# A change to a kernel

A Trainium2 kernel in raw Bass. Each change is traced through the code before it is run; then its result is given, and at the end why.

## The inputs

The reference program's inputs, by name, type and shape:

~~~text
x: float32 [2048, 512]
src: int32 [67584]
dst: int32 [67584]
edge_attr_16: float32 [67584, 16]
edge_weight: float32 [67584]
L0_gnn_Wq: float32 [512, 512]
L0_gnn_bq: float32 [512]
L0_gnn_Wk: float32 [512, 512]
L0_gnn_bk: float32 [512]
L0_gnn_Wv: float32 [512, 512]
L0_gnn_bv: float32 [512]
L0_gnn_Wo: float32 [512, 512]
L0_gnn_bo: float32 [512]
L0_gnn_We: float32 [16, 8]
L0_gnn_be: float32 [8]
L1_gnn_W1: float32 [512, 512]
L1_gnn_b1: float32 [512]
L1_gnn_W2: float32 [512, 512]
L1_gnn_b2: float32 [512]
L1_gnn_W3: float32 [512, 512]
L1_gnn_b3: float32 [512]
L2_gnn_W: float32 [512, 512]
L2_gnn_b: float32 [512]
L3_gnn_weight: float32 [512, 512]
~~~

## The kernel

This version passes the check below. Parts that the changes do not touch are left out, as marked.

~~~python
from contextlib import ExitStack
import numpy as np
import concourse.bass as bass
from concourse import mybir
from concourse.alu_op_type import AluOpType as ALU
F32, F32R, BF16, F16 = mybir.dt.float32, mybir.dt.float32r, mybir.dt.bfloat16, mybir.dt.float16
I32, U32 = mybir.dt.int32, mybir.dt.uint32
ACT = mybir.ActivationFunctionType
AX = mybir.AxisListType
P = 128
N = 2048
D = 512
E = 67584
ED = 16
H = 8
HD = D // H
GN = 64
NT = N // P
KT = D // P
NGRAPH = N // GN
PARTS = 3
WHALF = P // 2
HGRAPH = NGRAPH // 2
NUNIT = N // 2
GTILES = NUNIT // P
CPT = GN // GTILES
BATCH = HGRAPH
NBATCH = P // BATCH
EPP = E // P
FIELDS = 3 + H
# ... lines 31 to 37 left out
    def of(self, instruction, by=1):
        instruction.then_inc(self.sem, by)
        self.value += by
        return self, self.value
def wait(engine, *marks):
    for mark in marks:
        if mark is None:
            continue
        if isinstance(mark, list):
            wait(engine, *mark)
            continue
        signals, value = mark
        if signals.seen.get(id(engine), 0) < value:
            engine.wait_ge(signals.sem, value)
            signals.seen[id(engine)] = value
def make_constants(nc, keep):
    pool = nc.gpsimd
    made = Signals(nc, "constants")
    a = made.of(pool.memset(keep["ident"][:], 0.0))
    wait(pool, a)
    a = made.of(pool.affine_select(out=keep["ident"][:], in_=keep["ident"][:], compare_op=ALU.not_equal, fill=1.0, base=0,
                                   pattern=[[-1, P]], channel_multiplier=1))
    exact = {"allow_small_or_imprecise_dtypes": True}
    for half in range(2):
        rows = slice(half * WHALF, (half + 1) * WHALF)
        wait(pool, a)
        a = made.of(pool.iota(keep["d0"][rows], pattern=[[1, CPT], [GN, HGRAPH]], base=half * HGRAPH * GN, channel_multiplier=0, **exact))
        wait(pool, a)
        a = made.of(pool.iota(keep["iota_cnt"][rows], pattern=[[1, CCOLS], [0, BATCH]], base=-half * NT, channel_multiplier=0, **exact))
    wait(pool, a)
    keep["constants"] = made.of(pool.iota(keep["iota_rep"][:], pattern=[[1, P], [0, BATCH]], base=0, channel_multiplier=0, **exact))
def scales_from_moments(nc, by_dve, by_act, moments, rstd, shift):
    dve, act = nc.vector, nc.scalar
    wait(dve, (by_dve, by_dve.value))
    mark = by_dve.of(dve.tensor_scalar(rstd[:], moments[:, :, 1], LN_EPS, None, ALU.add))
    wait(act, mark)
    mark = by_act.of(act.sqrt(rstd[:], rstd[:]))
    wait(dve, mark)
    mark = by_dve.of(dve.reciprocal(rstd[:], rstd[:]))
    wait(dve, mark)
    return by_dve.of(dve.scalar_tensor_tensor(shift[:], moments[:, :, 0], -1.0, rstd[:], ALU.mult, ALU.mult))
def edge_prep(nc, io, keep):
    pe, dve, act, pool, sp = nc.tensor, nc.vector, nc.scalar, nc.gpsimd, nc.sync
    by_pe, by_dve, by_act, by_pool = (Signals(nc, f"prep_{x}") for x in ("pe", "dve", "act", "pool"))
    with ExitStack() as mem:
        sb = lambda *a: mem.enter_context(nc.sbuf_tensor(*a))
        ps = lambda *a: mem.enter_context(nc.psum_tensor(*a))
        attr = sb("attr", [P, EPP * ED], F32)
        rec = sb("rec", [P, EPP, FIELDS], F32)
        src_i = sb("src_i", [P, EPP], I32)
        dst_i = sb("dst_i", [P, EPP], I32)
        dst_next = sb("dst_next", [P, EPP], I32)
        step_f = sb("step_f", [P, EPP], F32)
        graph_i = sb("graph_i", [P, EPP], I32)
        class_i = sb("class_i", [P, EPP], I32)
        graph_key = sb("graph_key", [P, EPP], BF16)
        class_key = sb("class_key", [P, EPP], BF16)
        ew = sb("ew", [P, EPP], F32)
# ... lines 96 to 98 left out
        iota_hist = sb("iota_hist", [P, GN, 66], BF16)
        graph_hot = sb("graph_hot", [P, 2, NGRAPH, 66], BF16)
        class_hot = sb("class_hot", [P, 2, GN, 66], BF16)
        pad = sb("pad", [1, WHALF * FIELDS], F32)
        small = sb("small", [P, 1024], F32)
        small_i = sb("small_i", [P, 160], I32)
        x_part = sb("x_part", [P, 2, 4, D], F32)
        stats = sb("stats0", [P, 8 * NT], F32)
        turn_ps = ps("turn_ps", [P, 2, 512], F32)
        eb_ps = ps("eb_ps", [P, 2, 512], F32)
        hist_ps = ps("hist_ps", [P, 512], F32)
        misc_ps = ps("misc_ps", [P, 512], F32)
        in_src, in_dst, in_attr, in_w, in_we = (Signals(nc, f"in_{x}") for x in ("src", "dst", "attr", "w", "we"))
        got_dst = in_dst.of(sp.dma_start(dst_i[:], io["dst"].rearrange("(p j) -> p j", p=P)), 16)
        last = P - 1
# ... lines 114 to 120 left out
        got_we = in_we.of(sp.dma_start(be_row[:], io["L0_gnn_be"].unsqueeze(0).to_broadcast([P, H])), 16)
        got_attr = in_attr.of(act.dma_start(attr[:], io["edge_attr_16"].rearrange("(p j) f -> p (j f)", p=P)), 16)
# ... lines 123 to 125 left out
        in_next.of(sp.dma_start(dst_next[0:last, :], io["dst"][1:1 + last * EPP].rearrange("(p j) -> p j", p=last)), 16)
        got_next = in_next.of(sp.dma_start(dst_next[last:P, 0:EPP - 1], io["dst"][1 + last * EPP:E].unsqueeze(0)), 16)
        x_view = io["x"].rearrange("(t p) d -> p t d", p=P)
        in_x = [Signals(nc, f"in_x_stats{i}") for i in range(2)]
# ... lines 130 to 137 stand in the diff
        turned_free, eb_free, attr_t_free = [None, None], [None, None], [None, None]
        turned = {}
        rec_view = io["rec_dram"][0:E, :].rearrange("(p j) f -> p j f", p=P)
        def turn_attr(i0):
            s = i0 // per % 2
# ... lines 143 to 149 stand in the diff
            wait(act, t, attr_t_free[s])
            cols = slice(0, len(blocks) * P)
            turned_free[s] = turned[i0] = by_act.of(act.copy(attr_t[:, s, cols], turn_ps[:, s, cols]))
        def edge_bias(i0):
            n = min(8, nblk8 - i0)
            e = (i0 // 8) % 2
            if i0 == 0:
                turn_attr(0)
            wait(pe, got_we, eb_free[e])
            for j0 in range(i0, i0 + n, per):
# ... lines 160 to 162 left out
                for i in range(j0, min(j0 + per, nblk8)):
                    mm = pe.matmul(eb_ps[:, e, (i - i0) * 64:(i - i0 + 1) * 64], attr_t[:, s, (i - j0) * P:(i - j0 + 1) * P],
                                   we_diag[:].rearrange("p h e -> p (h e)"), start=True, stop=True)
                attr_t_free[s] = by_pe.of(mm)
            wait(dve, attr_t_free[s], got_we)
            eb = eb_ps[:, e, 0:n * 64].rearrange("p (b h e) -> p b e h", h=H, e=8)
            out = rec[:, i0 * 8:(i0 + n) * 8, 3:3 + H].rearrange("p (b e) h -> p b e h", e=8)
            eb_free[e] = by_dve.of(dve.tensor_tensor(out, eb, be_row[:].unsqueeze(1).unsqueeze(1).to_broadcast([P, n, 8, H]), ALU.add))
# ... lines 171 to 176 stand in the diff
        wait(dve, p_i)
# ... lines 178 to 192 stand in the diff
            used[c % 2] = by_pe.of(mm)
            if c == 2:
                wait(pool, got_src, got_w, got_dst)
                by_pool.of(pool.tensor_copy(rec[:, :, 0], src_i[:]))
# ... lines 197 to 202 left out
        def norm_part():
            i = parts_seen[0]
            parts_seen[0] += 1
            wait(dve, x_got[i])
            for t in range(4 * i, 4 * i + 4):
                mark = by_dve.of(dve.bn_stats(stats[:, 6 * t:6 * t + 6], x_part[:, i % 2, t % 4]))
            if i + 2 < NT // 4:
                wait(sp, mark)
                x_got.append(in_x[i % 2].of(sp.dma_start(x_part[:, i % 2], x_view[:, 4 * i + 8:4 * i + 12, :]), 16))
            wait(dve, mark)
            for t in range(4 * i, 4 * i + 4):
                by_dve.of(dve.bn_aggr(moments[:, t, :], stats[:, 6 * t:6 * t + 6]))
        def norm_scales():
            while parts_seen[0] < NT // 4:
                norm_part()
            scales_from_moments(nc, by_dve, by_act, moments, keep["rstd"], keep["shift"])
        cnt, ones, base, end, first = (small[0:NGRAPH, i * GN:(i + 1) * GN] for i in range(5))
        low = small[:, 6 * GN:6 * GN + NGRAPH]
# ... lines 221 to 227 stand in the diff
        a = by_dve.of(dve.tensor_reduce(row[0:NGRAPH], cnt, axis=AX.X, op=ALU.add))
        wait(pool, b)
        lowered = by_pool.of(pool.affine_select(out=low[0:NGRAPH], in_=low[0:NGRAPH], compare_op=ALU.is_gt, fill=0.0, base=0,
                                                pattern=[[1, NGRAPH]], channel_multiplier=-1))
        wait(pe, a, lowered)
        c0 = by_pe.of(pe.matmul(misc_ps[0:NGRAPH, 0:1], low[0:NGRAPH], row[0:NGRAPH], start=True, stop=True))
        wait(dve, c0)
        a = by_dve.of(dve.tensor_copy(base[:, 0:1], misc_ps[0:NGRAPH, 0:1]))
        wait(dve, a)
        a = by_dve.of(dve.tensor_tensor_scan(end, ones, cnt, base[:, 0:1], ALU.mult, ALU.add))
        wait(dve, a)
        a = by_dve.of(dve.tensor_tensor(first, end, cnt, ALU.subtract))
        wait(dve, a)
        a = by_dve.of(dve.tensor_scalar(span_i, cnt, float(WHALF - 1), None, ALU.add))
# ... lines 242 to 246 left out
        a = by_dve.of(dve.tensor_reduce(span_max[0:NGRAPH], span_i, axis=AX.X, op=ALU.max))
# ... lines 248 to 257 left out
        b = by_dve.of(dve.tensor_scalar(rounds, span_all, 1.0, -float(E // WHALF), ALU.max, ALU.add))
        wait(dve, a, b)
        a = by_dve.of(dve.tensor_tensor(rounds, rounds, flag, ALU.mult))
# ... lines 261 to 266 stand in the diff
        graph_of = small[0:NGRAPH, 11 * GN:11 * GN + 2 * P].rearrange("p (z n) -> p z n", z=2)
        m0 = by_pool.of(pool.memset(mask, 1.0))
        wait(pool, m0)
        m0 = by_pool.of(pool.affine_select(out=mask, in_=mask, compare_op=ALU.is_ge, fill=0.0, base=0,
                                           pattern=[[0, GTILES], [-HGRAPH, CPT]], channel_multiplier=1))
# ... lines 272 to 277 stand in the diff
        wait(pe, a, b)
        for z in range(2):
            mm = pe.matmul(misc_ps[:, 8 + z * GN:8 + (z + 1) * GN], graph_of[:, z], first, start=True, stop=True)
        spread = by_pe.of(mm)
        wait(dve, spread, masked)
        for z in range(2):
            a = by_dve.of(dve.tensor_tensor(chosen, misc_ps[:, 8 + z * GN:8 + (z + 1) * GN], mask, ALU.mult))
            wait(dve, a)
            a = by_dve.of(dve.tensor_reduce(start_at[:, :, z:z + 1], chosen.rearrange("p (t c) -> p t c", t=GTILES), axis=AX.X, op=ALU.add))
# ... lines 287 to 297 stand in the diff
def build_matrices(nc, io, keep):
    pool = nc.gpsimd
    with ExitStack() as mem:
        sb = lambda *a: mem.enter_context(nc.sbuf_tensor(*a))
        ps = lambda *a: mem.enter_context(nc.psum_tensor(*a))
        place = keep["x"][:].rearrange("p t d -> p (t d)").bitcast(BF16)
        n_src = 2 * P * BATCH
        room = {
            "gathered": sb("gathered", [P, 2, WHALF * FIELDS], F32),
# ... lines 307 to 320 left out
            "turn_ps": ps("turn2_ps", [P, 2, 512], F32),
# ... lines 322 to 326 left out
        first = {n: Signals(nc, f"first_{n}") for n in names}
# ... lines 328 to 330 left out
        build_round(nc, io, keep, room, first, True)
# ... lines 332 to 341 left out
def build_round(nc, io, keep, room, signals, first):
    pe, dve, act, pool, sp = nc.tensor, nc.vector, nc.scalar, nc.gpsimd, nc.sync
    ident, count, bias, starts = keep["ident"], keep["count"], keep["bias"], keep["starts"]
    by_pe, by_dve, by_act, by_pool = (signals[x] for x in ("pe", "dve", "act", "pool"))
# ... lines 346 to 349 left out
    w_slab, w_old, w_new, turn_ps, cnt_ps, w_ps, bias_ps = (
        room[x] for x in ("w_slab", "w_old", "w_new", "turn_ps", "cnt_ps", "w_ps", "bias_ps"))
    dlocal = fields[:, 1, :]
    a = by_dve.of(dve.tensor_scalar(idx_f[:], starts[:], float(E), float(FIELDS), ALU.min, ALU.mult))
    wait(dve, a)
    indexed = by_dve.of(dve.tensor_copy(idx[:], idx_f[:]))
    by_dve.of(dve.tensor_scalar(starts[:], starts[:], float(WHALF), None, ALU.add))
    records = io["rec_dram"].rearrange("e f -> (e f)").unsqueeze(1)
    gather_read = [None]
    turned_free = [None, None]
# ... lines 360 to 369 left out
    def prep_fields(t):
        nonlocal evacuated
        wait(pe, got[0])
        view = gathered[:].rearrange("p z (e f) -> p f (z e)", f=FIELDS)
        for f0 in range(0, FIELDS, 4):
            n = min(4, FIELDS - f0)
            bank = (f0 // 4) % 2
            wait(pe, turned_free[bank])
# ... lines 378 to 411 left out
    def hots(n):
        t, i = divmod(n, NBATCH)
        s, ts = n % 2, t % 2
        cols = slice(i * BATCH, (i + 1) * BATCH)
# ... lines 416 to 473 left out
    def weight_chunk(m):
        q, c = divmod(m, 4)
        bank = m % 2
        wait(pe, slab_done[q % 2], turned_free[bank])
# ... lines 478 to 480 left out
        if first:
            wait(act, slab_free[q % 2], new_free[bank])
            turned_free[bank] = by_act.of(act.copy(w_new[:, bank], turn_ps[:, bank]))
        else:
            wait(dve, slab_free[q % 2], old_got[bank], new_free[bank])
            old_free[bank] = turned_free[bank] = by_dve.of(dve.tensor_tensor(w_new[:, bank], turn_ps[:, bank], w_old[:, bank], ALU.add))
        load_old(m + 2)
        wait(sp, turned_free[bank])
# ... lines 489 to 499 left out
    hots(0)
    last = GTILES * NBATCH - 1
    for n in range(last + 1):
        t, i = divmod(n, NBATCH)
        if n < last:
            hots(n + 1)
# ... lines 506 to 529 left out
def attention(nc, io, keep):
    pe, dve, act, pool, sp = nc.tensor, nc.vector, nc.scalar, nc.gpsimd, nc.sync
    ident, x, rstd, shift = keep["ident"], keep["x"], keep["rstd"], keep["shift"]
    bias = keep["bias"][:].rearrange("p (h t) m -> p h t m", h=H)
    by_pe, by_dve, by_act, by_pool = (Signals(nc, f"att_{n}") for n in ("pe", "dve", "act", "pool"))
    with ExitStack() as mem:
        sb = lambda *a: mem.enter_context(nc.sbuf_tensor(*a))
        ps = lambda *a: mem.enter_context(nc.psum_tensor(*a))
        wq = keep["wq"]
        wk, wv, wo = (sb(f"w{n}_sb", [P, KT, D], F32) for n in "kvo")
        bq_col, bk_col, bv_row, bo_row, got_b = (keep[n] for n in ("bq_col", "bk_col", "bv_row", "bo_row", "got_b"))
        h = sb("h0", [P, 2, D], F32)
# ... lines 542 to 544 left out
        v = sb("v", [P, 2, 2, D], F32)
        prob = sb("prob", [P, 2, D + GN], F32)
        prob_t = sb("prob_t", [P, 2, D], F32)
# ... lines 548 to 552 left out
        s_ps = ps("s_ps", [P, 2, 2, H // 2 * GN], F32)
        pt_ps = ps("pt_ps", [P, 2, 512], F32)
        av_ps = ps("av_ps", [P, 2, 512], F32)
        SLABS = NT // 2
        x_view = io["x"].rearrange("(t p) d -> p t d", p=P)
        x_got = {}
        def load_x(slab):
            x_got[slab] = Signals(nc, f"in_x{slab}").of(sp.dma_start(x[:, 2 * slab:2 * slab + 2, :], x_view[:, 2 * slab:2 * slab + 2, :]), 16)
# ... lines 561 to 565 left out
        wait(sp, in_w["v"])
        for slab in range(2, SLABS):
            load_x(slab)
        scale = float(HD) ** -0.5
# ... lines 570 to 595 stand in the diff
        def project(slab):
            nonlocal h_t_free, proj_n
            z = slab % 2
            for j in range(2):
                t = 2 * slab + j
                wait(act, x_got[slab], h_free[j])
                relued = by_act.of(act.activation(h[:, j], x[:, t, :], ACT.Relu, bias=shift[:, t:t + 1], scale=rstd[:, t:t + 1]))
                wait(pool, relued, got_b)
                x_plus[t] = by_pool.of(pool.tensor_tensor(x[:, t, :], x[:, t, :], bo_row[:], ALU.add))
                wait(pe, relued, pt_free[j])
                for k in range(KT):
                    mm = pe.transpose(pt_ps[:, j, k * P:(k + 1) * P], h[:, j, k * P:(k + 1) * P], ident[:])
                h_free[j] = by_pe.of(mm)
                wait(act, h_free[j], h_t_free)
                pt_free[j] = turned = by_act.of(act.copy(h_t[:, :, j * P:(j + 1) * P], pt_ps[:, j].rearrange("p (k n) -> p k n", k=KT)))
# ... lines 611 to 613 left out
            for w, n in ((wq, "q"), (wk, "k")):
                for m in range(KT):
# ... lines 616 to 620 left out
                    a = by_pe.of(mm)
                    if n == "q":
                        wait(act, a, qk_free)
                        proj_free[s] = by_act.of(act.activation(q_t[:, m, :], proj_ps[:, s, 0:2 * P], ACT.Identity,
                                                                bias=bq_col[:, m:m + 1], scale=scale))
                    else:
                        wait(dve, a, qk_free)
                        proj_free[s] = by_dve.of(dve.tensor_scalar(k_t[:, m, :], proj_ps[:, s, 0:2 * P], bk_col[:, m:m + 1], None, ALU.add))
                    if m == KT - 1:
                        done.append(proj_free[s])
                    yield
            for j in range(2):
# ... lines 633 to 637 left out
                h_t_free = by_pe.of(mm)
                wait(dve, h_t_free, v_free[z])
                proj_free[s] = by_dve.of(dve.tensor_tensor(v[:, z, j, :], proj_ps[:, s], bv_row[:], ALU.add))
                if j == 1:
                    done.append(proj_free[s])
                yield
            slab_done[z] = done
        def scores(slab, j):
            nonlocal qk_free, s_free
            t = 2 * slab + j
            wait(pe, *slab_done[slab % 2], s_free)
            for g in range(2):
                nodes = slice(j * P + g * GN, j * P + (g + 1) * GN)
                for hd in range(H):
                    rows = slice(hd % 2 * HD, (hd % 2 + 1) * HD)
                    mm = pe.matmul(s_ps[g * GN:(g + 1) * GN, hd % 2, j, hd // 2 * GN:(hd // 2 + 1) * GN], q_t[rows, hd // 2, nodes],
                                   k_t[rows, hd // 2, nodes], start=True, stop=True)
            qk_free = by_pe.of(mm)
            p3 = prob[:, j, 0:D].rearrange("p (h m) -> p h m", h=H)
            wide = [P, H, GN]
            wait(dve, qk_free, prob_free[j])
            for odd in range(2):
                a = s_free = by_dve.of(dve.tensor_tensor(
                    p3.rearrange("p (h o) m -> p o h m", o=2)[:, odd], s_ps[:, odd, j].rearrange("p (h m) -> p h m", m=GN),
                    bias.rearrange("p (h o) t m -> p o h t m", o=2)[:, odd, :, t], ALU.add))
# ... lines 663 to 665 left out
            a = by_dve.of(dve.tensor_tensor(p3, p3, row_max[:, j].unsqueeze(2).to_broadcast(wide), ALU.subtract))
            wait(act, a)
            a = by_act.of(act.activation(prob[:, j, 0:D], prob[:, j, 0:D], ACT.Exp))
            wait(dve, a)
            a = by_dve.of(dve.tensor_reduce(row_sum[:, j], p3, axis=AX.X, op=ALU.add))
            wait(dve, a)
            a = by_dve.of(dve.reciprocal(row_sum[:, j], row_sum[:, j]))
            wait(dve, a)
            a = by_dve.of(dve.tensor_tensor(p3, p3, row_sum[:, j].unsqueeze(2).to_broadcast(wide), ALU.mult))
            wait(dve, a)
            prob_done[j] = by_dve.of(dve.tensor_copy(prob[:, j, D:D + GN], prob[:, j, 0:GN]))
        def mix(slab, j):
            nonlocal prob_t_free, att_t_free, proj_n
            t, z = 2 * slab + j, slab % 2
            for odd in range(2):
                wait(pe, prob_done[j], pt_free[odd])
                for i in range(KT):
                    c = i * P + odd * GN
                    mm = pe.transpose(pt_ps[:, odd, i * P:(i + 1) * P], prob[:, j, c:c + P], ident[:])
                a = prob_free[j] = by_pe.of(mm)
                wait(act, a, prob_t_free)
                pt_free[odd] = by_act.of(act.copy(prob_t[:, odd], pt_ps[:, odd]))
                yield
            wait(pe, *pt_free, *av_free)
            for g in range(2):
                rows = slice(g * GN, (g + 1) * GN)
                for hd in range(H):
# ... lines 693 to 696 left out
                    mm = pe.matmul(av_ps[hd % 2 * HD:(hd % 2 + 1) * HD, g, hd // 2 * GN:(hd // 2 + 1) * GN],
                                   v[rows, z, j, hd * HD:(hd + 1) * HD],
                                   prob_t[rows, odd, block * P + g * GN:block * P + (g + 1) * GN], start=True, stop=True)
                prob_t_free = v_free[z] = by_pe.of(mm)
                wait(act, prob_t_free, att_t_free)
                av_free[g] = by_act.of(act.copy(att_t[:, :, g * GN:(g + 1) * GN], av_ps[:, g, 0:KT * GN].rearrange("p (k n) -> p k n", k=KT)))
# ... lines 703 to 705 left out
            wait(pe, *av_free, proj_free[s], in_w["o"])
            for k in range(KT):
                mm = pe.matmul(proj_ps[:, s], att_t[:, k, :], wo[:, k, :], start=k == 0, stop=k == KT - 1)
            att_t_free = by_pe.of(mm)
            wait(dve, att_t_free, x_plus[t])
            proj_free[s] = by_dve.of(dve.tensor_tensor(x[:, t, :], x[:, t, :], proj_ps[:, s], ALU.add))
# ... lines 712 to 714 left out
            by_dve.of(dve.bn_aggr(moments[:, t, :], stats[:, 6 * t:6 * t + 6]))
            wait(sp, proj_free[s])
            stored[0] = out_x.of(sp.dma_start(io["x_dram"][t * P:(t + 1) * P, :], x[:, t, :]), 16)
            yield
# ... lines 719 to 724 stand in the diff
            scores(slab, 0)
            next(ending, None)
            next(following, None)
            scores(slab, 1)
            for _ in range(5):
                next(following, None)
            for _ in mix(slab, 0):
                next(following, None)
            ending = mix(slab, 1)
            for _ in range(3):
# ... lines 735 to 737 left out
        scales_from_moments(nc, by_dve, by_act, moments, rstd, shift)
        wait(sp, stored[0])
        nc.all_engine_barrier()
def graph_layers(nc, io, keep):
    pe, dve, act, pool, sp = nc.tensor, nc.vector, nc.scalar, nc.gpsimd, nc.sync
    ident, count = keep["ident"], keep["count"]
    by_pe, by_dve, by_act, by_pool = (Signals(nc, f"gcn_{n}") for n in ("pe", "dve", "act", "pool"))
    GROUPS, PER = 4, NT // 4
    COLS = PER * P
    with ExitStack() as mem:
        sb = lambda *a: mem.enter_context(nc.sbuf_tensor(*a))
        ps = lambda *a: mem.enter_context(nc.psum_tensor(*a))
        g = sb("g", [P, NT, 2, D], F32R)
        h_t = sb("h_gcn_t", [P, KT, N], F32)
# ... lines 752 to 758 stand in the diff
        stats = sb("stats2", [P, 8 * PER], F32)
        rstd, shift = sb("rstd1", [P, PER], F32), sb("shift1", [P, PER], F32)
        banks = ps("banks", [P, 8, 512], F32)
        turn_ps, prod_ps, agg_ps = banks[:, 0:2], banks[:, 2:4], banks[:, 4:8]
        chunk = split[:, 0].rearrange("p (r c) -> p r c", r=4)
        h_parts = split[:, 0].rearrange("p (r z k n) -> p r z k n", r=2, z=2, k=KT)
        w_parts = split[:, 1:3].rearrange("p z (k d) -> p z k d", k=KT)
        x_view = io["x_dram"].rearrange("(t p) d -> p t d", p=P)
        in_w, in_b = Signals(nc, "in_gcn_w"), Signals(nc, "in_gcn_b")
        in_x, out_x = ([Signals(nc, f"{n}_x1_{i}") for i in range(PER)] for n in ("in", "out"))
# ... lines 769 to 775 stand in the diff
            for b in range(PER):
                wait(sp, *tile_free[b])
            return in_w.of(sp.dma_start(tiles[:], weight_view(io[name])), 16)
        def split_weights(k, got, place=tiles):
            wait(act, got, w_free)
            a = by_act.of(act.copy(w_parts[:, 0, k], place[:, k]))
# ... lines 782 to 785 left out
        def split_turned_weights(o, got):
            bank = o % 2
            wait(pe, got, turn_free[bank])
            for i in range(KT):
                mm = pe.transpose(turn_ps[:, bank, i * P:(i + 1) * P], tiles[:, o, i * P:(i + 1) * P], ident[:])
            turned = by_pe.of(mm)
            source = turn_ps[:, bank].rearrange("p (i o) -> p i o", i=KT)
            hi, lo = (w_parts[:, z, :, o * P:(o + 1) * P] for z in range(2))
            wait(act, turned, w_free)
            a = by_act.of(act.copy(hi, source))
            wait(dve, a)
            turn_free[bank] = by_dve.of(dve.tensor_tensor(lo, source, hi.bitcast(F32), ALU.subtract))
            tile_free[o] = [turned]
            return turn_free[bank]
        def load_x(t, b):
            wait(sp, stored[t], *tile_free[b])
            x_got[b] = in_x[b].of(sp.dma_start(tiles[:, b], x_view[:, t, :]), 16)
        def norm_scales(first, ready):
            slots = slice(first, first + len(ready))
            moments = stats[:, 6 * PER:].rearrange("p (t two) -> p t two", two=2)
            for b, mark in zip(range(first, PER), ready):
                wait(dve, mark)
                a = by_dve.of(dve.bn_stats(stats[:, 6 * b:6 * b + 6], tiles[:, b]))
# ... lines 809 to 811 left out
            wait(dve, a, scales_free)
            a = by_dve.of(dve.tensor_scalar(rstd[:, slots], moments[:, slots, 1], LN_EPS, None, ALU.add))
            wait(act, a)
            a = by_act.of(act.sqrt(rstd[:, slots], rstd[:, slots]))
            wait(dve, a)
            a = by_dve.of(dve.reciprocal(rstd[:, slots], rstd[:, slots]))
            wait(dve, a)
            return by_dve.of(dve.scalar_tensor_tensor(shift[:, slots], moments[:, slots, 0], -1.0, rstd[:, slots], ALU.mult, ALU.mult))
        def relu_tile(b, normed, rstd_col=None, shift_col=None):
# ... lines 821 to 838 stand in the diff
                    out = h_t[:, k].rearrange("p (v b) -> p v b", b=NGRAPH)[:, :, 2 * t:2 * t + 2]
                    a = by_act.of(act.copy(out, source[:, k].rearrange("p (b v) -> p v b", b=2)))
            else:
                a = by_act.of(act.copy(h_t[:, :, t * P:(t + 1) * P], source))
            turn_free[bank] = a
            return a
        split_n = 0
        def split_h(t, h_ready):
            nonlocal split_n, h_t_free
# ... lines 848 to 851 left out
            wait(act, h_ready, chunk_free[2 * s], chunk_free[2 * s + 1])
            a = by_act.of(act.copy(hi, source))
            wait(dve, a)
            h_t_free = by_dve.of(dve.tensor_tensor(lo, source, hi.bitcast(F32), ALU.subtract))
            return s, h_t_free
        def product(t, h_split, w_ready, scale, bias_row):
            nonlocal w_free
# ... lines 859 to 864 left out
            done = by_pe.of(mm)
            w_free = chunk_free[2 * s] = chunk_free[2 * s + 1] = done
            result = prod_ps[:, s]
            if bias_row is not None:
                wait(dve, done)
                done = by_dve.of(dve.tensor_tensor(result, result, bias_row, ALU.add))
            wait(act, done, g_free)
            hi, lo = g[:, t, 0], g[:, t, 1]
            if scale is None:
                a = by_act.of(act.copy(hi, result))
                wait(dve, a)
                b = by_dve.of(dve.tensor_tensor(lo, result, hi.bitcast(F32), ALU.subtract))
            else:
                a = by_act.of(act.activation(hi, result, ACT.Copy, scale=scale[:, t:t + 1]))
                wait(dve, a)
                b = by_dve.of(dve.scalar_tensor_tensor(lo, result, scale[:, t:t + 1], hi.bitcast(F32), ALU.mult, ALU.subtract))
            prod_free[s] = b
            return b
        def products(h_ready, w_ready, scale, bias_row, before=lambda t: None):
            ready, ahead = [], None
            for t in range(NT + 1):
                if t < NT:
                    before(t)
                    following = split_h(t, h_ready[t])
                if t > 0:
                    ready.append(product(t - 1, ahead, w_ready, scale, bias_row))
# ... lines 891 to 893 left out
        def sums(g_ready, turned, finish, aside):
            nonlocal g_free
            steps = [(c, i) for c in range(GROUPS) for i in range(NT)]
            copied = {}
            def copy_chunk(n):
                if n < len(steps):
                    c, i = steps[n]
                    wait(dve, chunk_free[n % 4])
                    copied[n] = chunk_read[i] = by_dve.of(dve.tensor_copy(chunk[:, n % 4], count[:, i, c * COLS:(c + 1) * COLS]))
            for n in range(3):
                copy_chunk(n)
            for n, (c, i) in enumerate(steps):
                copy_chunk(n + 3)
                wait(pe, copied[n], g_ready[i])
                done = []
                for b in range(4):
# ... lines 910 to 915 left out
                    if i == NT - 1 or b == 3:
                        done.append(by_pe.of(mm))
                chunk_free[n % 4] = g_free = done[-1]
# ... lines 919 to 924 left out
        w_place = h_t[:, :, N - D:N]
        got = in_w.of(sp.dma_start(w_place, weight_view(io["L1_gnn_W1"])), 16)
        for b in range(2, PER):
            load_x(b, b)
        w_ready = [split_weights(k, got, w_place) for k in range(KT)]
        h_t_free = w_ready[-1]
        for b in range(PER):
            tile_free[b] = []
        with nc.allow_non_contiguous_dma(reason="a bias by partitions"):
# ... lines 934 to 951 stand in the diff
                mm = pe.matmul(agg_ps[:, c, b * P:(b + 1) * P], dis1[:, t:t + 1].to_broadcast([P, P]), ident[:], start=True, stop=True)
            a = by_pe.of(mm)
# ... lines 954 to 963 stand in the diff
            nonlocal dis2_done
            a = by_dve.of(dve.tensor_reduce(dis2[:, i:i + 1], count[:, i], axis=AX.X, op=ALU.add))
            if i == NT - 1:
                wait(act, a)
                a = by_act.of(act.sqrt(dis2[:], dis2[:]))
                wait(dve, a)
                dis2_done = by_dve.of(dve.reciprocal(dis2[:], dis2[:]))
        dis2_done = None
        def next_weights(split_one, after):
            w_ready.clear()
            aside = {(0, 1 + k): [lambda k=k: w_ready.append(split_one(k, staged[0]))] for k in range(KT)}
            aside[0, 5] = [after]
            return aside
        for layer in range(2):
            marks = [None] * GROUPS
            def to_h_t(c, done):
                cols = slice(c * COLS, (c + 1) * COLS)
                for k in range(KT):
                    wait(dve, done[k], h_t_free, dis_row_set)
                    wait(act, got_b)
                    agg_free[k] = by_dve.of(dve.tensor_tensor(h_t[:, k, cols], agg_ps[:, k], dis_row[:, cols], ALU.mult))
                    wait(act, agg_free[k])
                    marks[c] = by_act.of(act.activation(h_t[:, k, cols], h_t[:, k, cols], ACT.Relu, bias=b_col[:, layer, k:k + 1]))
            def stage():
                staged[0] = load_weights("L1_gnn_W3" if layer == 0 else "L2_gnn_W")
            aside = next_weights(split_weights, stage)
            if layer == 0:
                for i in range(NT):
                    aside[1 + i // 6, 1 + i % 6 * 2] = [lambda i=i: sum_out(i)]
            sums(g_ready, True, to_h_t, aside)
# ... lines 994 to 1000 stand in the diff
                    t = c * PER + b
                    mark = finish_tile(t, b, done[b])
                    ready.append(mark)
                    wait(sp, mark)
                    stored[t] = out_x[b].of(sp.dma_start(x_view[:, t, :], tiles[:, b]), 16)
# ... lines 1006 to 1014 stand in the diff
            aside = next_weights(split_one, lambda: load_group(0))
            for c in range(1, GROUPS):
                for b in range(PER):
                    aside[c, 3 + 2 * b] = [lambda b=b: relu(b)]
                    aside[c, 4 + 2 * b] = [lambda c=c, b=b: turn(c - 1, b)]
# ... lines 1020 to 1042 stand in the diff
            wait(act, done)
            a = by_act.of(act.activation(agg_ps[:, b], agg_ps[:, b], ACT.Relu, scale=dis2[:, t:t + 1]))
# ... lines 1045 to 1051 stand in the diff
        raw_got, raw_free = {}, {i: chunk_read[i] for i in range(NT)}
        def load_raw(n):
            half, q = divmod(n, NT)
            wait(sp, raw_free[q])
            raw_got[n] = in_raw[q].of(sp.dma_start(raw[:, q], io["weight_dram"][q, :, half * HALF:(half + 1) * HALF]), 16)
# ... lines 1057 to 1065 stand in the diff
        wait(sp, h_t_free, *stored)
        x_all_got = in_x_all.of(sp.dma_start(x_all, x_view), 16)
        part = split[:].rearrange("p s (z c) -> p s z c", z=2)
        part_free = [[chunk_free[0], chunk_free[2], w_free]] * 3
        part_ready = {}
        def split_raw(n):
# ... lines 1072 to 1075 left out
            a = by_act.of(act.copy(part[:, s, 0], raw[:, q]))
# ... lines 1077 to 1084 left out
        outs = [Signals(nc, f"out_y{i}") for i in range(PER)]
        y_free = [tile_free[b] for b in range(PER)]
        out_view = io["out"].rearrange("(t p) d -> p t d", p=P)
        for n in range(2 * NT):
            half, q = divmod(n, NT)
            split_raw(n + 2)
            wait(pe, part_ready[n], g_ready[q])
            for b in range(8):
# ... lines 1093 to 1097 left out
                if q == NT - 1 or b == 7:
                    done = by_pe.of(mm)
                if q == NT - 1:
                    t = half * 8 + b
                    slot = t % PER
                    wait(dve, done, x_all_got, *y_free[slot])
                    acc_free[b] = by_dve.of(dve.scalar_tensor_tensor(tiles[:, slot], banks[:, b], 0.0, x_all[:, t], ALU.max, ALU.add))
                    wait(sp, acc_free[b])
                    y_free[slot] = [outs[slot].of(sp.dma_start(out_view[:, t, :], tiles[:, slot]), 16)]
            part_free[n % 3] = [done]
        for slot in range(PER):
# ... lines 1109 to 1112 left out
def program(nc, io):
    io = dict(io)
    io["rec_dram"] = nc.dram_tensor("rec_dram", [E + WHALF, FIELDS], F32, kind="Internal").ap()
    io["weight_dram"] = nc.dram_tensor("weight_dram", [NT, P, N], F32, kind="Internal").ap()
    io["x_dram"] = nc.dram_tensor("x_dram", [N, D], F32, kind="Internal").ap()
    with ExitStack() as mem:
        sb = lambda *a: mem.enter_context(nc.sbuf_tensor(*a))
        keep = {
            "ident": sb("ident", [P, P], F32),
            "starts": sb("starts", [P, GTILES * 2], F32),
            "rounds": sb("rounds", [P, 1], I32),
# ... lines 1124 to 1130 stand in the diff
            build = lambda *a: edges.enter_context(nc.sbuf_tensor(*a))
# ... lines 1132 to 1138 stand in the diff
            keep["wq"] = build("wq_sb", [P, KT, D], F32)
            keep["got_wq"] = Signals(nc, "in_wq").of(nc.sync.dma_start(keep["wq"][:], weight_view(io["L0_gnn_Wq"])), 16)
            keep["bq_col"], keep["bk_col"] = build("bq_col", [P, KT], F32), build("bk_col", [P, KT], F32)
            keep["bv_row"], keep["bo_row"] = build("bv_row", [P, D], F32), build("bo_row", [P, D], F32)
            in_b = Signals(nc, "in_b")
            with nc.allow_non_contiguous_dma(reason="a bias by partitions"):
                for n in "qk":
                    in_b.of(nc.sync.dma_start(keep[f"b{n}_col"][:], column_view(io[f"L0_gnn_b{n}"])), 16)
            for n in "vo":
                keep["got_b"] = in_b.of(nc.sync.dma_start(keep[f"b{n}_row"][:], io[f"L0_gnn_b{n}"].unsqueeze(0).to_broadcast([P, D])), 16)
# ... lines 1149 to 1151 left out
def kernel(**inputs):
# ... lines 1153 to 1155 left out
    arrays, io = {}, {}
    for name in INPUTS:
        a = np.ascontiguousarray(inputs[name])
        arrays[f"in_{name}"] = a
        io[name] = nc.dram_tensor(f"in_{name}", a.shape, mybir.dt.from_np(a.dtype), kind="ExternalInput").ap()
    io["out"] = nc.dram_tensor("out_x", [N, D], F32, kind="ExternalOutput").ap()
# ... lines 1162 to 1164 left out
~~~

## The check

Each version is built for the chip and then run in the instruction-level simulator with its race detector on. The run must end, and the outputs must be finite and agree with the reference within bounds. A version can fail by a data race, a semaphore race, a deadlock, NaN or inf, wrong values, a read of memory that it has not written, or a refusal by the build. The simulator fills memory that was never written with NaN and refuses most reads of bytes that still belong to an earlier tile. The race detector takes semaphore waits and drains, with what follows from them, as order. Queue order serves between TensorE's matmuls and transposes, except in the row-tile case below; on another engine it does not order a compute instruction's write after an earlier compute instruction's read, whatever the distance. It also counts as data races, when nothing orders them, two engines on one PSUM bank and 32-partition quadrant, reads included; two matmuls from different row tiles of one tiling mode into one bank and quadrant; and two Pool instructions in which different Q7 cores both read or both write the same 16 partitions, the cores being counted from each operand's start partition. A wait on an engine's compute instruction covers its earlier compute instructions. Most reads of SBUF or PSUM bytes last written under another tensor's name are refused, padding included.

## Change 1, to the kernel above

~~~diff
--- before.py
+++ after.py
@@ -130,8 +130,6 @@
         wait(sp, got_attr)
         x_got = [in_x[i].of(sp.dma_start(x_part[:, i], x_view[:, 4 * i:4 * i + 4, :]), 16) for i in range(2)]
         ident = keep["ident"]
-        wait(pe, keep["constants"])
-        wait(dve, keep["constants"])
         out_rec = Signals(nc, "out_rec")
         nblk8 = EPP // 8
         per = 4
@@ -143,7 +141,7 @@
             blocks = range(i0, min(i0 + per, nblk8))
             if not blocks:
                 return
-            wait(pe, got_attr, turned_free[s])
+            wait(pe, got_attr, keep["constants"], turned_free[s])
             for i in blocks:
                 mm = pe.transpose(turn_ps[:, s, (i - i0) * P:(i - i0 + 1) * P], attr[:, i * P:(i + 1) * P], ident[:])
             t = by_pe.of(mm)
@@ -171,6 +169,7 @@
             wait(sp, eb_free[e], fields_set)
             return out_rec.of(sp.dma_start(rec_view[:, 8 * i0:8 * (i0 + n)], rec[:, 8 * i0:8 * (i0 + n)]), 16)
         made_iota = by_pool.of(pool.iota(iota_hist[:], pattern=[[1, GN], [0, 66]], base=0, channel_multiplier=0, allow_small_or_imprecise_dtypes=True))
+        make_constants(nc, keep)
         wait(dve, made_iota, got_dst)
         g_i = by_dve.of(dve.tensor_scalar(graph_i[:], dst_i[:], 6, None, ALU.logical_shift_right))
         p_i = by_dve.of(dve.tensor_scalar(class_i[:], dst_i[:], GN - 1, None, ALU.bitwise_and))
@@ -178,15 +177,19 @@
         by_dve.of(dve.tensor_copy(graph_key[:], graph_i[:]))
         keys = by_dve.of(dve.tensor_copy(class_key[:], class_i[:]))
         wait(dve, keys)
-        used = [None, None]
-        for c in range(EPP // 66):
+        used, hots = [None, None], {}
+        def hist_hots(c):
             wait(dve, used[c % 2])
             cols = slice(c * 66, (c + 1) * 66)
             by_dve.of(dve.tensor_tensor(graph_hot[:, c % 2], iota_hist[:, 0:NGRAPH],
                                         graph_key[:, cols].unsqueeze(1).to_broadcast([P, NGRAPH, 66]), ALU.is_equal))
-            hots = by_dve.of(dve.tensor_tensor(class_hot[:, c % 2], iota_hist[:],
-                                               class_key[:, cols].unsqueeze(1).to_broadcast([P, GN, 66]), ALU.is_equal))
-            wait(pe, hots)
+            hots[c] = by_dve.of(dve.tensor_tensor(class_hot[:, c % 2], iota_hist[:],
+                                                  class_key[:, cols].unsqueeze(1).to_broadcast([P, GN, 66]), ALU.is_equal))
+        hist_hots(0)
+        for c in range(EPP // 66):
+            if c + 1 < EPP // 66:
+                hist_hots(c + 1)
+            wait(pe, hots[c])
             for j in range(66):
                 mm = pe.matmul(hist_ps[0:NGRAPH, 0:GN], graph_hot[:, c % 2, :, j], class_hot[:, c % 2, :, j],
                                start=c == 0 and j == 0, stop=c == EPP // 66 - 1 and j == 65)
@@ -221,7 +224,7 @@
         row, viol, flag, rounds, span_max, viol_all, span_all = (small[:, 7 * GN + i:7 * GN + i + 1] for i in range(7))
         span_i = small_i[0:NGRAPH, 0:GN]
         wait(dve, used[(EPP // 66 - 1) % 2])
-        a = by_dve.of(dve.tensor_copy(cnt, hist_ps[0:NGRAPH, 0:GN]))
+        cnt_set = a = by_dve.of(dve.tensor_copy(cnt, hist_ps[0:NGRAPH, 0:GN]))
         by_dve.of(dve.memset(ones, 1.0))
         b = by_dve.of(dve.memset(low, 1.0))
         wait(dve, a, b)
@@ -261,6 +264,18 @@
         b = by_dve.of(dve.tensor_scalar(first, first, flag[0:NGRAPH], None, ALU.mult))
         wait(dve, a, b)
         keep["rounds_set"] = by_dve.of(dve.tensor_scalar(keep["rounds"][0:1, :], rounds[0:1], float(E // WHALF), None, ALU.add))
+        wait(pe, cnt_set, keep["constants"])
+        for z in range(2):
+            mm = pe.matmul(misc_ps[z * GN:(z + 1) * GN, 256:256 + NT], cnt, ident[0:NGRAPH, 0:NGRAPH].rearrange("g (t z) -> g z t", z=2)[:, z],
+                           start=True, stop=True)
+        a = by_pe.of(mm)
+        dis1 = keep["dis1"]
+        wait(dve, a)
+        a = by_dve.of(dve.tensor_scalar(dis1[:], misc_ps[:, 256:256 + NT], 1.0, 1.0, ALU.add, ALU.max))
+        wait(act, a)
+        a = by_act.of(act.sqrt(dis1[:], dis1[:]))
+        wait(dve, a)
+        by_dve.of(dve.reciprocal(dis1[:], dis1[:]))
         mask = small[:, 8 * GN:9 * GN]
         chosen = small[:, 9 * GN:10 * GN]
         start_at = keep["starts"][:].rearrange("p (t z) -> p t z", z=2)
@@ -272,6 +287,7 @@
         wait(pool, m0)
         masked = by_pool.of(pool.affine_select(out=mask, in_=mask, compare_op=ALU.is_ge, fill=0.0, base=HGRAPH - 1,
                                                pattern=[[0, GTILES], [HGRAPH, CPT]], channel_multiplier=-1))
+        wait(dve, keep["constants"])
         for z in range(2):
             a = by_dve.of(dve.tensor_copy(graph_of[:, z].rearrange("p (c b) -> p c b", c=CPT),
                                           ident[0:NGRAPH, z * HGRAPH:(z + 1) * HGRAPH].unsqueeze(1).to_broadcast([NGRAPH, CPT, HGRAPH])))
@@ -287,11 +303,10 @@
             wait(dve, a)
         padded = by_dve.of(dve.memset(pad[:], -1.0))
         wait(sp, padded)
-        stored = out_rec.of(sp.dma_start(io["rec_dram"][E:E + WHALF, :].rearrange("e f -> (e f)").unsqueeze(0), pad[:]), 16)
+        out_rec.of(sp.dma_start(io["rec_dram"][E:E + WHALF, :].rearrange("e f -> (e f)").unsqueeze(0), pad[:]), 16)
         for i0 in range(8 * (EPP // 66 - 3), nblk8, 8):
             stored = edge_bias(i0)
-            if i0 // 8 % 2 == 0:
-                norm_part()
+            norm_part()
         norm_scales()
         wait(sp, stored)
         nc.all_engine_barrier()
@@ -570,26 +585,9 @@
         wait(dve, got_b)
         bq_scaled = by_dve.of(dve.tensor_scalar(bq_col[:], bq_col[:], scale, None, ALU.mult))
         wait(act, bq_scaled)
-        count, ones, dis1 = keep["count"], keep["ones"], keep["dis1"]
-        by_dve.of(dve.memset(ones[:], 1.0))
-        for t in range(NT):
-            diag = count[:, t, t * P:(t + 1) * P]
-            looped = by_dve.of(dve.tensor_tensor(diag, diag, ident[:], ALU.add))
-        wait(pe, looped)
-        for t in range(NT):
-            for i in range(NT):
-                mm = pe.matmul(av_ps[:, 0, t:t + 1], count[:, i, t * P:(t + 1) * P], ones[:], start=i == 0, stop=i == NT - 1)
-        a = by_pe.of(mm)
-        wait(dve, a)
-        degree_read = a = by_dve.of(dve.tensor_scalar(dis1[:], av_ps[:, 0, 0:NT], 1.0, None, ALU.max))
-        wait(act, a)
-        a = by_act.of(act.sqrt(dis1[:], dis1[:]))
-        wait(dve, a)
-        by_dve.of(dve.reciprocal(dis1[:], dis1[:]))
         h_t_free = att_t_free = prob_t_free = qk_free = s_free = None
         h_free, proj_free, prob_free, v_free = ([None, None] for _ in range(4))
-        pt_free, prob_done = [None, None], [None, None]
-        av_free = [degree_read, None]
+        pt_free, prob_done, av_free = ([None, None] for _ in range(3))
         proj_n = 0
         slab_done = [[], []]
         x_plus = {}
@@ -719,6 +717,10 @@
         out_x, stored = Signals(nc, "out_x0"), [None]
         for _ in project(0):
             pass
+        count = keep["count"]
+        for t in range(NT):
+            diag = count[:, t, t * P:(t + 1) * P]
+            by_dve.of(dve.tensor_tensor(diag, diag, ident[:], ALU.add))
         ending = iter(())
         for slab in range(SLABS):
             following = project(slab + 1) if slab + 1 < SLABS else iter(())
@@ -752,7 +754,7 @@
         split = sb("split", [P, 3, KT * D], F32R)
         dis_row = sb("dis_row", [P, N], F32)
         tiles = sb("tiles", [P, PER, D], F32)
-        h = sb("h_gcn", [P, D], F32)
+        h = sb("h_gcn", [P, 2, D], F32)
         dis1, dis2 = keep["dis1"], sb("dis2", [P, NT], F32)
         b_col = sb("b_col", [P, 2, KT], F32)
         b_row = sb("b_row", [P, D], F32)
@@ -769,7 +771,8 @@
         turn_free, prod_free, agg_free = [None] * 2, [None] * 2, [None] * PER
         chunk_free = [None] * 4
         tile_free = [[] for _ in range(PER)]
-        w_free = h_free = h_t_free = g_free = scales_free = None
+        h_free = [None, None]
+        w_free = h_t_free = g_free = scales_free = None
         stored = [None] * NT
         x_got = [None] * PER
         def load_weights(name):
@@ -821,18 +824,17 @@
             nonlocal scales_free
             if rstd_col is None:
                 rstd_col, shift_col = rstd[:, b:b + 1], shift[:, b:b + 1]
-            wait(act, normed, h_free)
-            a = scales_free = by_act.of(act.activation(h[:], tiles[:, b], ACT.Relu, bias=shift_col, scale=rstd_col))
+            wait(act, normed, h_free[b % 2])
+            a = scales_free = by_act.of(act.activation(h[:, b % 2], tiles[:, b], ACT.Relu, bias=shift_col, scale=rstd_col))
             tile_free[b] = tile_free[b] + [a]
             return a
         def turn_tile(t, relued, by_graph):
-            nonlocal h_free
             bank = t % 2
             wait(pe, relued, turn_free[bank])
             for k in range(KT):
-                mm = pe.transpose(turn_ps[:, bank, k * P:(k + 1) * P], h[:, k * P:(k + 1) * P], ident[:])
-            h_free = by_pe.of(mm)
-            wait(act, h_free, h_t_free)
+                mm = pe.transpose(turn_ps[:, bank, k * P:(k + 1) * P], h[:, bank, k * P:(k + 1) * P], ident[:])
+            h_free[bank] = by_pe.of(mm)
+            wait(act, h_free[bank], h_t_free)
             source = turn_ps[:, bank].rearrange("p (k n) -> p k n", k=KT)
             if by_graph:
                 for k in range(KT):
@@ -934,18 +936,20 @@
             in_b.of(sp.dma_start(b_col[:, 0, :], column_view(io["L1_gnn_b1"])), 16)
             in_b.of(sp.dma_start(b_col[:, 1, :], column_view(io["L1_gnn_b2"])), 16)
         got_b = in_b.of(sp.dma_start(b_row[:], io["L1_gnn_b3"].unsqueeze(0).to_broadcast([P, D])), 16)
-        def start_pair(pair):
+        pair_relued = {}
+        def relu_pair(pair):
             first = pair % 2 * 2
-            marks = []
             for b in range(first, first + 2):
+                t = 2 * pair + b - first
                 tile_free[b] = []
-                t = 2 * pair + b - first
-                relued = relu_tile(b, x_got[b], keep["rstd"][:, t:t + 1], keep["shift"][:, t:t + 1])
-                marks.append(turn_tile(t, relued, False))
+                pair_relued[t] = relu_tile(b, x_got[b], keep["rstd"][:, t:t + 1], keep["shift"][:, t:t + 1])
                 if t + 4 < NT:
                     load_x(t + 4, b)
-            return marks
-        h_ready = start_pair(0)
+        def turn_pair(pair):
+            return [turn_tile(t, pair_relued[t], False) for t in (2 * pair, 2 * pair + 1)]
+        relu_pair(0)
+        h_ready = turn_pair(0)
+        relu_pair(1)
         for c in range(GROUPS):
             for b in range(PER):
                 t = c * PER + b
@@ -954,10 +958,14 @@
             wait(act, a)
             agg_free[c] = by_act.of(act.copy(dis_row[:, c * COLS:(c + 1) * COLS], agg_ps[:, c]))
         dis_row_set = agg_free[GROUPS - 1]
-        h_ready += start_pair(1)
+        h_ready += turn_pair(1)
+        relu_pair(2)
         def pair_ahead(t):
-            if t % 2 == 0 and t + 4 < NT:
-                h_ready.extend(start_pair(t // 2 + 2))
+            pair = t // 2 + 2
+            if t % 2 == 0 and pair < NT // 2:
+                h_ready.extend(turn_pair(pair))
+            if t % 2 == 1 and pair + 1 < NT // 2:
+                relu_pair(pair + 1)
         g_ready = products(h_ready, w_ready, dis1, None, pair_ahead)
         staged = [load_weights("L1_gnn_W2")]
         def sum_out(i):
@@ -994,7 +1002,7 @@
             g_ready = products([marks[t // PER] for t in range(NT)], w_ready, dis1, None)
         def sums_into_x(g_ready, split_one, finish_tile, by_graph):
             h_ready = [None] * NT
-            relued, normed = [None], [None]
+            relued, normed = {}, [None]
             def finish(c, done):
                 ready = []
                 for b in range(PER):
@@ -1006,9 +1014,9 @@
                     tile_free[b] = [stored[t]]
                 normed[0] = norm_scales(0, ready)
             def relu(b):
-                relued[0] = relu_tile(b, normed[0])
+                relued[b] = relu_tile(b, normed[0])
             def turn(c, b):
-                h_ready[c * PER + b] = turn_tile(c * PER + b, relued[0], by_graph)
+                h_ready[c * PER + b] = turn_tile(c * PER + b, relued[b], by_graph)
             def load_group(c):
                 for b in range(PER):
                     load_x(c * PER + b, b)
@@ -1020,23 +1028,22 @@
                 aside[c, 10].append(lambda c=c: load_group(c))
             sums(g_ready, False, finish, aside)
             def last(b):
-                relu(b)
                 turn(GROUPS - 1, b)
-            return h_ready, last
+            return h_ready, last, relu
         def finish_layer1(t, b, done):
             wait(pool, x_got[b], got_b)
             a = by_pool.of(pool.tensor_tensor(tiles[:, b], tiles[:, b], b_row[:], ALU.add))
             wait(dve, done, a)
             agg_free[b] = by_dve.of(dve.scalar_tensor_tensor(tiles[:, b], agg_ps[:, b], dis1[:, t:t + 1], tiles[:, b], ALU.mult, ALU.add))
             return agg_free[b]
-        h_ready, last = sums_into_x(g_ready, split_turned_weights, finish_layer1, False)
+        h_ready, last, relu_last = sums_into_x(g_ready, split_turned_weights, finish_layer1, False)
         wait(sp, agg_free[PER - 1])
         got_b = in_b.of(sp.dma_start(b_row[:], io["L2_gnn_b"].unsqueeze(0).to_broadcast([P, D])), 16)
         wait(dve, got_b)
         wait(act, dis2_done)
         def last_ahead(t):
-            if t % 2 == 1 and t // 2 < PER:
-                last(t // 2)
+            if t < 2 * PER:
+                relu_last(t // 2) if t % 2 == 0 else last(t // 2)
         g_ready = products(h_ready, w_ready, dis2, b_row[:], last_ahead)
         staged[0] = load_weights("L3_gnn_weight")
         def finish_layer2(t, b, done):
@@ -1045,7 +1052,7 @@
             wait(dve, a, x_got[b])
             agg_free[b] = by_dve.of(dve.tensor_tensor(tiles[:, b], tiles[:, b], agg_ps[:, b], ALU.add))
             return agg_free[b]
-        h_ready, last = sums_into_x(g_ready, split_weights, finish_layer2, True)
+        h_ready, last, relu_last = sums_into_x(g_ready, split_weights, finish_layer2, True)
         HALF = N // 2
         raw = count[:].rearrange("p t n -> p (t n)").bitcast(F32).rearrange("p (r c) -> p r c", c=HALF)
         in_raw = [Signals(nc, f"in_raw{i}") for i in range(NT)]
@@ -1057,9 +1064,12 @@
         wait(sp, g_free)
         for n in range(NT):
             load_raw(n)
+        relu_last(0)
         for b in range(PER):
+            if b + 1 < PER:
+                relu_last(b + 1)
             last(b)
-        wait(act, h_free)
+        wait(act, *h_free)
         g_ready = products([h_ready[-1]] * NT, w_ready, None, None)
         x_all = h_t[:].rearrange("p k n -> p (k n)").rearrange("p (t d) -> p t d", d=D)
         in_x_all = Signals(nc, "in_x_all")
@@ -1124,7 +1134,6 @@
             "rstd": sb("rstd0", [P, NT], F32),
             "shift": sb("shift0", [P, NT], F32),
             "dis1": sb("dis1", [P, NT], F32),
-            "ones": sb("ones", [P, 1], F16),
         }
         keep["count"] = sb("count", [P, NT, N], F16)
         with ExitStack() as edges:
@@ -1132,7 +1141,6 @@
             keep["d0"] = build("d0", [P, P], F32)
             keep["iota_rep"] = build("iota_rep", [P, P, BATCH], BF16)
             keep["iota_cnt"] = build("iota_cnt", [P, CCOLS, BATCH], BF16)
-            make_constants(nc, keep)
             edge_prep(nc, io, keep)
             keep["bias"] = build("bias", [P, H * NT, GN], F32)
             keep["x"] = build("x_sb", [P, NT, D], F32)
~~~

### Trace

1. Hunks in order.
 - `edge_prep`: the PE and DVE waits on `keep["constants"]` go; `turn_attr` waits on it instead.
 - `make_constants` moves in after `made_iota` (`ident`, `d0`, `iota_cnt`, `iota_rep`).
 - Histogram one-hots become `hist_hots(c)`, one chunk ahead (`graph_hot`, `class_hot`, two slots).
 - `cnt_set` names the copy of `hist_ps`.
 - New block: two matmuls into `misc_ps[..., 256:272]`, then `dis1` by DVE, ACT, DVE.
 - `wait(dve, keep["constants"])` before `graph_of`.
 - Pad store mark dropped; `norm_part()` on every tail trip.
 - `attention`: degree matmuls and `ones` removed, diagonal add moved after `project(0)`.
 - `graph_layers`: `h` becomes `[P, 2, D]`, `h_free` a pair, relu and turn separated in `relu_pair`/`turn_pair`, `relu_last`/`last`.
 - `program`: `ones` and the old `make_constants` call removed.

2. Constants. Is `ident` read before it is made? PE's first printed use is in `turn_attr`, with `wait(pe, got_attr, keep["constants"], turned_free[s])`. Its calls run after `make_constants` has set the key. DVE's first printed use is `graph_of`, behind the new wait. That same DVE wait precedes `build_matrices`, which needs `d0` and the iotas. Inside `make_constants` each Pool step waits on the step before it. The preceding `iota_hist` iota and the `ident` memset both start at partition 0 and cover 128 partitions, so core k has the same partitions in both. Closed.

3. `hist_hots`. EPP is 528, so there are 8 chunks. At c=0, chunks 0 and 1 fill slots 0 and 1 with no earlier user. At c=1, chunk 2 waits `used[0]`, set at c=0. At c=6, chunk 7 waits `used[1]` from c=5. At c=7 nothing is prepared. PE for c waits `hots[c]`, already issued on DVE. DVE for c+1 needs PE only up to c-1, so there is no cycle. The final count copy waits `used[1]`, from c=7. Closed.

4. Values of `dis1`. `cnt[g, c]` counts edges with dst = 64g+c. For z, the moving view of `ident` picks columns 2t+z, so out[c, t] = cnt[2t+z, c] lands on partition 64z+c. Node t*128+64z+c belongs to graph 2t+z, class c: the layout of `dis1[:, t]`. The added 1.0 replaces the self loop that the old diagonal add put into the degree. The operands are fp32 in SBUF with K=32, M=64, N=16, and the output starts at partition 0 or 64. Each matmul has `start=True`; nothing accumulates in `misc_ps` across them. The arithmetic agrees with the old column sum, if `count` columns are dst.

5. Ordering of those matmuls in `misc_ps`. It is a `[P, 512]` F32 tensor, one 2 KiB bank. Earlier users: PE `c0` writes `misc_ps[0:NGRAPH, 0:1]`, then `wait(dve, c0)` and DVE `tensor_copy(base[:, 0:1], misc_ps[0:NGRAPH, 0:1])` reads it. The new PE instruction is preceded by `wait(pe, cnt_set, keep["constants"])`. Does that cover the DVE read? `cnt_set` is the copy from `hist_ps`, issued before the row reduction `a`. PE already waited on that `a` before `c0`. Since `wait` skips any value at or below `seen`, the DVE part emits nothing. The constants mark is a Pool count, also passed long before. So the added wait orders nothing after `c0`.

6. Do other PE waits intervene? Lines 242-246 and 248-257 are left out. If they have no PE work, for instance a Pool reduction giving `viol_all` and `span_all`, PE goes straight from `c0` to the z=0 matmul. That matmul writes partitions 0-63 of the bank while DVE may be reading partitions 0-31 of it for `base`. The columns differ (0 against 256:272), but the Trainium skill's PSUM page says that a TensorE write and a VectorE read in one bank and quadrant collide at any addresses; the check counts it too.

7. If the hidden lines do have PE work that carries the maxima, PE waits for DVE before it and DVE evacuates the result after it. `spread` starts at column 8, which suggests that columns 1 to 7 of this same bank serve such small results. The evacuating DVE read then comes after PE's last wait, and the new matmul again has no wait on it. A detour through another bank, with a wait past the `base` copy, would close this. The former first PE use after this stretch, `spread`, stands behind `wait(pe, a, b)`, whose marks come from late DVE copies; the new pair does not. Finding: an unordered PE write against a DVE read in one bank and quadrant.

8. Later users of the bank. `spread` waits on `graph_of` marks issued on DVE after the read of `misc_ps[:, 256:272]`, so that pair is ordered. The chain DVE, ACT sqrt, DVE reciprocal on `dis1` has a wait at each step. Closed.

9. Tail of `edge_prep`. i0 is 40, 48, 56, 64: four `norm_part()` calls for NT//4 = 4 parts, with `x_got` growing from two marks to four. A call in a hidden line would overrun the list; none is printed. The pad store still counts on `out_rec`, and the last `stored` is a later total on it, so the wait covers it. Closed on the printed lines.

10. `attention`. `av_free` starts as None and the `av_ps` degree use is gone, so nothing needs it. The diagonal add touches only `count`, once for each t; the next reader is behind `all_engine_barrier()`.

11. `graph_layers`. Slot b%2 equals bank t%2, since pair bases are even. First trips: relu 0,1; turn 0,1; relu 2,3, waiting both `h_free`; turn 2,3; relu 4,5. In products, t=0 turns pair 2 and t=1 relus pair 3. At t=10 pair 7 is turned; at t=11 pair 8 fails the bound. `h_ready[t]` exists each time. In `sums_into_x`, relu at step 3+2b precedes turn at 4+2b, and the tile reload is at step 10. `last_ahead` reaches t=7, before split 12 needs it. The final loop issues relu b+1 after turn b-1 freed that slot. Closed.

12. Space for graph layers, bytes per partition: `g` 65536, `h_t` 32768, `split` 24576, `dis_row` 8192, `tiles` 8192, `h` 4096, `b_row` 2048, `count` 65536 give 210944. `ident` adds 512 and the small tensors about 600, near 212050. That is below about 208 KiB. It fits on the printed declarations.

13. Weighing. The `dis1` values, the one-hot pipeline, the `h` slots and the space hold. The added matmuls into `misc_ps` wait on a stale mark, and the DVE reads of that bank after `c0` have no printed order against them. The forecast is a data race in `edge_prep`, a PSUM bank conflict; what remains uncertain is only the hidden stretch before them.

Verdict before the run: it fails with a data race (chance of passing: 14 in 100).

### Result

The version failed with a data race.

~~~text
PsumBankConflict: PSUM bank conflict (core 0): DVE READ(misc_ps) and the earlier PE WRITE(misc_ps) both use PSUM bank 5, partitions 0-31, and nothing orders them: the earlier instruction is PE instruction #614 and engine DVE is only synchronized with PE instructions through #613.
Prior Instruction I-840 :  PE Matmult out=[dt.float32@misc_ps_set+256:[[512, 64], [1, 16]]] in=[dt.float32@ident_set:[[128, 32], [2, 16]], dt.float32@small_set:[[1024, 32], [1, 64]]] start_tensor_calc=True stop_tensor_calc=True tile_size=(32, 64) tile_position=(0, 0) 
Current Instruction I-809 : DVE TensorCopy wait:S[prep_pe]>=30 out=[dt.float32@small_set+128:[[1024, 32], [1, 1]]] in=[dt.float32@misc_ps_set:[[512, 32], [1, 1]]]  update:S[prep_dve]++1
~~~

## Trying a fix

Step 6 found this: DVE I-809 is the copy to `base[:, 0:1]`, synchronized with PE only through #613; PE #614, I-840, is the z=0 matmul into bank 5. `cnt_set` predates that copy, so PE must wait on `keep["rounds_set"]`, a later DVE mark.

~~~diff
--- before.py
+++ after.py
@@ -265,5 +265,5 @@
         wait(dve, a, b)
         keep["rounds_set"] = by_dve.of(dve.tensor_scalar(keep["rounds"][0:1, :], rounds[0:1], float(E // WHALF), None, ALU.add))
-        wait(pe, cnt_set, keep["constants"])
+        wait(pe, cnt_set, keep["rounds_set"], keep["constants"])
         for z in range(2):
             mm = pe.matmul(misc_ps[z * GN:(z + 1) * GN, 256:256 + NT], cnt, ident[0:NGRAPH, 0:NGRAPH].rearrange("g (t z) -> g z t", z=2)[:, z],
~~~

The `rounds_set` mark comes after the `base` copy on DVE, so waiting on it orders the read before both new matmuls. It is issued before them and needs neither, so no cycle arises. No memory or bank use changes. The remaining risk is a second fault behind the first, in the moved constants, the `h` slots or left-out lines; the printed orders there hold, so passing is likely. Chance of passing: 85 in 100.

The patched version passed the check.

The run confirms that the wait on `keep["rounds_set"]` removes the race and that no second fault shows; the patched version was not run on a chip. The patch cures the fault. It asks for somewhat more order than needed, giving up overlap of the two matmuls with DVE work between the `base` copy and that mark. Marking the copy and waiting on that would do. Every part of the change stays.

## Why change 1 failed

The check and the message state one rule: two engines may not use one PSUM bank and 32-partition quadrant when nothing orders them; the Trainium skill's PSUM page has it that they may not use it at the same time, whatever the columns. Before the change, the next PE use of `misc_ps` was the `spread` matmuls, behind `wait(pe, a, b)` on later DVE marks. On a chip the page has such an overlap raise `PSUM_COLLISION` and mostly give the reader wrong data. Whether the timing overlaps is not run.

The trace in hindsight. The forecast was right, and by the real cause. Step 5 decided it: the added wait "orders nothing after `c0`". Step 6 then named the exact pair.

Steps 6 and 7 rested on left-out lines. The message settles that doubt: its two PE numbers are adjacent, so no PE instruction lies between `c0` and the first added matmul. Step 7's guess that columns 1 to 7 "serve such small results" through PE work in that stretch does not apply, though it was only conditional.

Recounts agree: 8 histogram chunks, tail trips 40, 48, 56, 64, and 210944 bytes in step 12. One detail in step 7 is wrong and changes nothing: of the marks in `wait(pe, a, b)` before `spread`, only `a` is a DVE copy, and `b` is the scaling of `first`. The patched version's pass also supports the closures on `hist_hots`, `norm_part`, the `h` slots and space, as far as the simulator goes.

To carry over. When a matmul is added into a PSUM bank that another engine still reads, check that its wait names the mark of that read or one ordered after it. A mark the engine has already passed emits no wait, and separate columns of the same bank and quadrant give no protection.
